# A change to a kernel

A Trainium2 kernel in raw Bass. Each change is traced through the code before it is run; then its result is given, and at the end why.

## The inputs

From the reference program:

~~~python
kernel_name = 'mk_gnn_resnorm_d4_gnn_r32_8bfa0f'
~~~

The reference program's inputs, by name, type and shape:

~~~text
x: float32 [3125, 64]
src: int32 [103125]
dst: int32 [103125]
edge_attr_32: float32 [103125, 32]
edge_weight: float32 [103125]
edge_weight1: float32 [103125, 1]
L0_gnn_W1: float32 [129, 64]
L0_gnn_b1: float32 [64]
L0_gnn_W2: float32 [64, 64]
L0_gnn_b2: float32 [64]
L1_gnn_We: float32 [32, 64]
L1_gnn_be: float32 [64]
L1_gnn_W1: float32 [64, 64]
L1_gnn_b1: float32 [64]
L1_gnn_W2: float32 [64, 64]
L1_gnn_b2: float32 [64]
L1_gnn_eps_gin: float32 []
L1_gnn_gamma: float32 [64]
L1_gnn_beta: float32 [64]
L2_gnn_layer_weights: float32 [4]
~~~

## The kernel

This version passes the check below. Parts that the changes do not touch are left out, as marked.

~~~python
from contextlib import ExitStack
import numpy as np
import concourse.bass as bass
from concourse import mybir
N, F, E, ED = 3125, 64, 103125, 32
P = 128
NB = -(-N // P)
NP = NB * P
SBE = 8 * P
NSB = -(-E // SBE)
EP = NSB * SBE
NT = EP // P
# ... lines 13 to 20 left out
CH = 512
NCH = N // CH
LASTW = 64
NCOL = NCH * CH + LASTW
# ... lines 25 to 29 left out
WQ = NWIN // 6
RES = 9
STR = NB - RES
# ... lines 33 to 37 left out
RING = 6
TURN_AT = 5
WTS, WTS1, WTSQ = 16 * 3, 16 * 3, 16 * 4
HALF = 96
# ... lines 42 to 45 left out
CORDER = [0, NCH] + list(range(1, NCH))
# ... lines 47 to 54 left out
WARM = 12
PER, SLICES, PARTS = 5 * P, 5, 3
GT = 2
TILES = ((6, 7), (6, 7))
PER2 = len(TILES[0]) + len(TILES[1])
TABW = PARTS * NB * F // 2
# ... lines 61 to 72 stand in the diff
class Signals:
    pass
def build(nc, x, src, dst, eattr, ew, ew1, W1_0, b1_0, W2_0, b2_0, We, be, W1_1, b1_1, W2_1, b2_1,
          eps_gin, gamma, beta, lw, xt, src_cols, out):
    f32, i32, bf16 = mybir.dt.float32, mybir.dt.int32, mybir.dt.bfloat16
    ALU, ACT, AX = mybir.AluOpType, mybir.ActivationFunctionType, mybir.AxisListType.X
    ds = bass.ds
    ctx = ExitStack()
    with ctx:
# ... lines 82 to 85 left out
        top = [0]
        def take(words):
            at = top[0]
            top[0] += words
            assert top[0] <= WORDS, (top[0], WORDS)
            return at
        def at(start, *shape, parts=P, part0=0):
            n = int(np.prod(shape))
            ap = arena[part0:part0 + parts, start:start + n]
            if len(shape) == 2:
                ap = ap.rearrange("p (a b) -> p a b", b=shape[1])
            if len(shape) == 3:
                ap = ap.rearrange("p (a b c) -> p a b c", b=shape[1], c=shape[2])
            return ap
        o_wres = take(RES * NCOL)
        o_w6 = take(STR * LASTW)
# ... lines 102 to 104 left out
        o_w2 = take(HALF)
# ... lines 106 to 108 left out
        o_l1 = take(4 * F + 3 * HALF)
        o_lo = top[0]
        Wres = at(o_wres, RES, NCOL)
        W6 = at(o_w6, STR, LASTW)
# ... lines 113 to 115 left out
        w2p = at(o_w2, HALF)
# ... lines 117 to 119 left out
        first = at(o_small + 1, 6, parts=WQ)
        wcols0 = at(o_small + 7, PW * WIN)
        first2 = at(o_small + 25, 2)
        flag = at(o_small + 27, 1, parts=1).bitcast(i32)
        worst = at(o_small + 28, 1, parts=1)
        onesM = ones.to_broadcast([P, P])
# ... lines 126 to 142 left out
        aggT = at(o_agg, NP)
# ... lines 144 to 146 left out
        X = at(o_tab, TABW).bitcast(bf16).rearrange("p (a s r f) -> p a s r f", a=SLICES, s=PARTS, f=F)
# ... lines 148 to 151 left out
        assert TABW + GT * (SLICES * P // 2 + 2 * P + NSB) + SLICES <= 3760 and NB * P == SLICES * PER
        G = at(o_g, 2, 8, FG)
        OH = at(o_oh, 2, 8, SPAN + 1)
        OHT = at(o_oht, 2, 4 * P, parts=2 * (SPAN + 1))
        QD = at(o_qd, 2, P, parts=2 * (SPAN + 1))
# ... lines 157 to 162 left out
        base_row = at(o_base, NSB, parts=1).bitcast(i32)
        idx = at(o_idx, 2, 8).bitcast(i32)
        lo_row = at(o_lorow, NWIN, parts=1).bitcast(i32)
        idxall = at(take(NCODE * 8), NCODE * 8).bitcast(i32)
        t = [o_wres]
        def tmp(words):
            a = t[0]
            t[0] += words
            assert t[0] <= o_iota
            return a
        dstN = at(tmp(SBE), SBE, parts=NROW).bitcast(i32)
        srcN = at(tmp(SBE), SBE, parts=NROW).bitcast(i32)
        ewN = at(tmp(SBE), SBE, parts=NROW)
        ew1N = at(tmp(SBE), SBE, parts=NSB)
        srcI = [at(tmp(SBE), SBE, parts=NROW).bitcast(i32) for _ in range(2)]
        rec = at(tmp(4 * SBE), SBE, 4, parts=NROW)
        dstF = at(tmp(SBE), SBE, parts=NROW)
        dstC = at(tmp(SBE), SBE, parts=NSB)
        bits = at(tmp(SBE), SBE, parts=NSB)
        over = at(tmp(6), 6, parts=NSB)
        bminD = at(tmp(NSB), NSB, parts=NSB)
        bB = at(tmp(NSB), NSB)
        starts = at(tmp(NWIN), NWIN, parts=NSB)
        above = at(tmp(NWIN), NWIN, parts=NSB)
        holds = at(tmp(NWIN), NWIN, parts=NSB)
        edges = at(tmp(2), 2, parts=NSB)
        below = at(tmp(CH), CH, parts=WQ)
        lohi = at(tmp(30), 30, parts=WQ)
# ... lines 191 to 194 left out
        srcT = at(tmp(GT * P), GT, P, parts=NCODE)
        hiT = at(tmp(GT * P), GT, P, parts=NCODE)
        codeT = at(tmp(GT * P), GT, P, parts=NCODE)
# ... lines 198 to 201 left out
        assert NCOL <= o_tab - o_alo and NCOL + 2 * P <= o_ew - o_g
        gen_row = at(o_agg, NCH * CH)
# ... lines 204 to 207 left out
        wcol = at(o_wrec + 8, 8)
        genOH = [at(o_alo + CH * b, CH) for b in range(2)]
        w1c = at(o_oh, F)
        lnA = at(o_alo, NB, F)
        lnB = at(o_alo + NB * F, NB, F)
        lnS = at(o_oht, 8, NB)
# ... lines 214 to 225 stand in the diff
        o_ring = take(RING * PIECE * CH)
# ... lines 227 to 232 stand in the diff
        post = at(take(4 * F), 4, F)
        nsc = at(take(12 * NB), 12, NB)
        lwt = at(take(16), 16)
        deg_str = at(take((NCH + 1) * STR), NCH + 1, STR)
        banks = [ctx.enter_context(nc.psum_tensor(f"bank{i}", [P, CH], f32)) for i in range(8)]
        psW = [banks[0][:, 0:NB * PAIR], banks[1][:, 0:NB * PAIR]]
# ... lines 239 to 253 left out
        d_w = dram("d_w", [P, NCH * CH // QC, STR, QC])
# ... lines 255 to 301 left out
        s.l1z = sem("l1z")
        s.ld_we = sem("ld_we")
        s.nc_v = sem("nc_v")
        s.nc_a = sem("nc_a")
        s.nc_t = sem("nc_t")
        s.ld_l1 = sem("ld_l1")
        s.ld_lw = sem("ld_lw")
        s.pc = [sem(f"pc{i}") for i in range(RING)]
# ... lines 310 to 329 left out
        def layer_signals(layer):
# ... lines 331 to 349 left out
            r.sel = sem(f"sel{layer}")
# ... lines 351 to 414 left out
        def _(sp):
# ... lines 416 to 427 left out
            def load_code(r, i, b):
                sp.wait_ge(r.soh, i)
                sp.dma_start(codes[:, b, :, :].rearrange("p z e -> p (z e)"), d_code[ds(i, 1), :].to_broadcast([P, GT * P])).then_inc(r.code[b], 16)
# ... lines 431 to 456 left out
            def ordered0():
                sp.dma_start(codes[:, 0, :, :].rearrange("p z e -> p (z e)"), d_code[0:1, :].to_broadcast([P, GT * P])).then_inc(R[0].code[0], 16)
# ... lines 459 to 470 left out
            def general0():
# ... lines 472 to 480 left out
                sp.dma_start(w1c, W1_0[2 * F:2 * F + 1, :].to_broadcast([P, F])).then_inc(s.gen_w1c, 16)
# ... lines 482 to 484 left out
            sp.wait_ge(s.l1z, 2)
            for o, i_ in ((w1n, W1_1), (w2n[0:F, 0:F], W2_1), (w2n[F:F + 1, 0:F], b2_1.rearrange("(o f) -> o f", o=1)),
                          (b1n, b1_1.rearrange("(f o) -> f o", o=1)),
                          (epsn, eps_gin.rearrange("(o k) -> o k", o=1).to_broadcast([P, 1])),
                          (gam, gamma.rearrange("(o f) -> o f", o=1).to_broadcast([P, F])),
                          (bet, beta.rearrange("(o f) -> o f", o=1).to_broadcast([P, F]))):
                sp.dma_start(o, i_).then_inc(s.ld_l1, 16)
            sp.wait_ge(s.nb_v, NB_WEBD)
            sp.wait_ge(s.l1z, 3)
            for j in range(4):
                sp.dma_start(WEBD[ED * j:ED * j + ED, F * j:F * j + F], We).then_inc(s.ld_we, 16)
            def ordered1():
                sp.dma_start(codes[:, 0, :, :].rearrange("p z e -> p (z e)"), d_code[0:1, :].to_broadcast([P, GT * P])).then_inc(R[1].code[0], 16)
# ... lines 498 to 501 left out
            def load_piece(j):
                c, part = j // NPC, j % NPC
                sp.dma_start(ring[:, j % RING, :].rearrange("p (q e) -> p q e", q=CH // QC),
                             d_w[:, c * (CH // QC):(c + 1) * (CH // QC), part * PIECE:(part + 1) * PIECE, :]
                             .rearrange("p q a e -> p q (a e)")).then_inc(s.pc[j % RING], 16)
            def piece_used(k, j):
                c, part = j // NPC, j % NPC
                if part == NPC - 1:
# ... lines 510 to 521 stand in the diff
                load_piece((j + RING) % NPIECE)
            with sp.Fori(1, KTOT - 1) as k:
                for j in range(NPIECE):
                    piece_used(k, j)
                    load_piece((j + RING) % NPIECE)
            for j in range(NPIECE - RING):
                piece_used(KTOT - 1, j)
                load_piece(j + RING)
            for t_, c in enumerate(CORDER):
                sp.wait_ge(s.nd_v, ND_GB + LN3_STEPS * (t_ + 1))
                if c < NCH:
                    sp.dma_start(out[CH * c:CH * c + CH, :].rearrange("(a p) f -> p a f", p=P), x2[:, 4 * c:4 * c + 4, :]).then_inc(s.st_out, 16)
# ... lines 534 to 537 left out
        def _(pool):
# ... lines 539 to 549 left out
            g.tensor_scalar(dstC, dstN[0:NSB, :], float(N - 1), None, ALU.min).then_inc(s.dst_c, 1)
            g.memset(at(o_qd, 2, P), 0.0).then_inc(s.clear, 1)
            g.iota(first, pattern=[[PAIR, 2], [STEP, PW]], base=0, channel_multiplier=2 * PAIR, allow_small_or_imprecise_dtypes=True).then_inc(s.consts, 1)
            g.iota(starts, pattern=[[PAIR, NPAIR], [STEP, PW]], base=0, channel_multiplier=0, allow_small_or_imprecise_dtypes=True).then_inc(s.consts, 1)
            g.iota(qtab0, pattern=[[P, SLICES]], base=0, channel_multiplier=1, allow_small_or_imprecise_dtypes=True).then_inc(s.consts, 1)
            g.iota(wcols0, pattern=[[STEP, PW], [1, WIN]], base=-PAIR, channel_multiplier=0, allow_small_or_imprecise_dtypes=True).then_inc(s.consts, 1)
# ... lines 556 to 562 stand in the diff
                pool.wait_ge(r.seg[b], h + 1)
                pool.nop(nofuse=True)
                for j in range(TILES[b][0]):
                    g.indirect_dma_start(G[:, b, j, 0:F], None, table,
                                         bass.IndirectOffsetOnAxis(ap=idx[:, b, j:j + 1], axis=0)).then_inc(r.g[b], 16)
            pool.wait_ge(s.flag, 1)
# ... lines 569 to 578 left out
                            g.indirect_dma_start(G[:, 1, j, 0:F], None, d_q,
                                                 bass.IndirectOffsetOnAxis(ap=idx[:, 1, j:j + 1], axis=0)).then_inc(r.m_g, 16)
            def general0():
                pool.wait_ge(s.st_q, 32)
                g.iota(iotaW, pattern=[[1, NP]], base=0, channel_multiplier=0, allow_small_or_imprecise_dtypes=True).then_inc(s.gen_iota, 1)
                general(R[0])
# ... lines 585 to 591 stand in the diff
            pool.wait_ge(s.l1z, 4)
            pool.wait_ge(s.st_t1, 16)
            def general1():
                general(R[1])
                pool.wait_ge(R[1].m_agg, (NCH + 1) * NSB + 1)
            def ordered1():
                edge_loop(pool, 1, superblock)
                for b in range(2):
# ... lines 600 to 608 stand in the diff
        def _(v):
            d = nc.vector
            start_rings(v, [s.pair_v, [s.pair_step]] + [x for r in R for x in (r.agg, r.add, [r.m_agg, r.soh])])
            V_IN = [0]
            def prep(ins):
                V_IN[0] += 1
# ... lines 615 to 620 left out
            assert V_IN[0] == V_DST
            v.wait_ge(s.ident, 3)
            line = dstF[0:NSB, :]
            prep(d.tensor_scalar(bminD, ident[0:NSB, 0:NSB], line[:, 0:1], None, ALU.mult))
            assert V_IN[0] == V_MIN
# ... lines 626 to 640 left out
            prep(d.tensor_reduce(over[:, 5:6], over[:, 0:5], AX, ALU.max))
            assert V_IN[0] == V_OVER
# ... lines 643 to 646 left out
            assert V_IN[0] == V_BASE
            v.wait_ge(s.bc_t, B_DST)
            for half in range(2):
                prep(d.tensor_tensor(rel.rearrange("p (i k) -> p k i", k=8)[:, 4 * half:4 * half + 4, :],
                                     banks[half][:, 0:4 * NSB].rearrange("p (k i) -> p k i", i=NSB),
                                     bB.unsqueeze(1).to_broadcast([P, 4, NSB]), ALU.subtract))
            assert V_IN[0] == V_REL
# ... lines 654 to 658 left out
            prep(d.scalar_tensor_tensor(codeT, hiT, float(-PER), srcT, ALU.mult, ALU.add))
            assert V_IN[0] == V_CODE
            v.wait_ge(s.bc_t, B_WORST)
            prep(d.tensor_reduce(worst, banks[7][0:1, 0:NSB], AX, ALU.max))
            assert V_IN[0] == V_WORST
# ... lines 664 to 676 left out
            def after(i):
                if i == 0:
                    low(d.scalar_tensor_tensor(edges[:, 0:1], ident[0:NSB, 0:1], -4096.0, line[:, 0:1], ALU.mult, ALU.add))
                    low(d.tensor_scalar(above, starts, edges[:, 0:1], None, ALU.is_gt))
                    low(d.scalar_tensor_tensor(holds, starts, edges[:, 1:2], above, ALU.is_le, ALU.mult))
                    assert V_LOW[0] == L_HOLDS
                    records()
                if i == 1:
                    v.wait_ge(s.low_t, 1)
                    low(d.tensor_copy(lohi[:, 0:6], banks[0][0:WQ, 0:6]))
                    assert V_LOW[0] == L_ROW0
                    for q in range(6):
                        for half in range(2):
                            v.wait_ge(s.low_t, 2 + 2 * q + half)
                            low(d.tensor_scalar(below, banks[half][0:WQ, :], first[:, q:q + 1], 0.0, ALU.is_lt, ALU.add,
                                                accum_out=lohi[:, 6 + 6 * half + q:7 + 6 * half + q]))
                if i == 2:
                    low(d.tensor_tensor(lohi[:, 18:24], lohi[:, 6:12], lohi[:, 12:18], ALU.add))
                    low(d.scalar_tensor_tensor(lohi[:, 18:24], lohi[:, 0:6], float(SBE), lohi[:, 18:24], ALU.mult, ALU.add))
# ... lines 696 to 713 left out
            def one_hots(r, i, h, b):
                v.wait_ge(r.seg[b], h + 1)
                d.tensor_tensor(OH[:, b, :, 0:SPAN],
                                rel[:, ds(8 * i, 8)].unsqueeze(2).to_broadcast([P, 8, SPAN]),
                                iotaP[:, 0:SPAN].unsqueeze(1).to_broadcast([P, 8, SPAN]), ALU.is_equal).then_inc(r.oh[b], 1)
                beside = OH[:, b][:, :, SPAN:SPAN + 1] if r is R[0] else G[:, b, :, F:F + 1]
                d.tensor_copy(beside, ewflat[:, ds(8 * i, 8)].unsqueeze(2)).then_inc(r.oh[b], 1)
            def source_one_hot(r, h, b):
                v.wait_ge(r.code[b], 16 * (h + 1))
                n = len(TILES[b])
                d.tensor_tensor(SOH[:, 0:n], codes[:, b, GT - n:GT].unsqueeze(2).to_broadcast([P, n, SLICES, P]),
                                qtab.unsqueeze(1).unsqueeze(3).to_broadcast([P, n, SLICES, P]), ALU.is_equal).then_inc(r.soh, 1)
            def select(r, i, h, b):
                for z, tile in enumerate(TILES[b]):
                    v.wait_ge(r.y, fetched(h, b) + z + 1)
                    d.scalar_tensor_tensor(psY[z], iota[:, 0:SLICES].unsqueeze(2).to_broadcast([P, SLICES, F]), hiS[:, tile - 8 + GT, ds(i, 1)], psY[z],
                                           ALU.is_equal, ALU.mult).then_inc(r.sel, 1)
                for z, tile in enumerate(TILES[b]):
                    v.wait_ge(r.sel, 2 * fetched(h, b) + z + 1)
                    d.tensor_reduce(G[:, b, tile, 0:F], psY[z].rearrange("p r f -> p f r"), AX, ALU.add).then_inc(r.sel, 1)
            def pair_low(k, kh, b):
                v.wait_ge(s.wrec[b], 16 * PW * (kh + 1))
                v.wait_ge(s.pair_t[b], kh + 1)
                w_ = wrec[:, b]
# ... lines 738 to 742 left out
                d.tensor_tensor(alo[:, b], bc(0, P), iotaP.unsqueeze(1).to_broadcast([P, PT, P]), ALU.is_equal).then_inc(s.pair_step, 1)
                d.tensor_tensor(hi1, bc(1, NB), iotaP[:, 0:NB].unsqueeze(1).to_broadcast([P, PT, NB]), ALU.is_equal).then_inc(s.pair_step, 1)
            def pair_outer(k, kh, b):
                w_ = wrec[:, b]
# ... lines 747 to 753 left out
                d.tensor_tensor(dsel, dsel, bc(3, WIN), ALU.mult).then_inc(s.pair_step, 1)
                v.wait_ge(s.pair_step, 5 * k + 5 + 1)
                d.tensor_tensor(outer[:, b].rearrange("p t (c j) -> p t c j", j=WIN),
                                hi1.unsqueeze(3).to_broadcast([P, PT, NB, WIN]),
                                dsel.unsqueeze(2).to_broadcast([P, PT, NB, WIN]), ALU.mult).then_inc(s.pair_v[b], 1)
            def superblock(r, i, h, b, k, kh, q, mb, qh, more):
# ... lines 760 to 762 left out
                v.wait_ge(r.sel, 2 * fetched(h, b) + 2 * len(TILES[b]))
# ... lines 764 to 792 left out
            def gen_block(n, resident):
# ... lines 794 to 796 left out
                with v.Fori(0, NT // 2) as h:
                    for b in range(2):
# ... lines 799 to 804 left out
                        d.scalar_tensor_tensor(gen_wn[b], gen_cur[b][:, 1:2], gen_n, gen_cur[b][:, 3:4], ALU.is_equal, ALU.mult).then_inc(s.gen_step, 1)
                        v.wait_ge(s.gen_step, steps * n + 4 * h + (2 * b + 4))
                        d.tensor_scalar(genA[b], iota, gen_cur[b][:, 0:1], gen_wn[b], ALU.is_equal, ALU.mult).then_inc(s.gen_op[b], 1)
            def general(r):
                steps = 5 if r is R[0] else 3
                with v.Fori(0, NSB) as i:
# ... lines 811 to 817 left out
                    if r is R[0]:
                        d.tensor_tensor(g0, g0, g1, ALU.add).then_inc(r.m_step, 1)
                        v.wait_ge(r.m_step, steps * i + 3)
                        d.tensor_tensor(g1, w1c.unsqueeze(1).to_broadcast([P, 8, F]), wcol.unsqueeze(2).to_broadcast([P, 8, F]), ALU.mult).then_inc(r.m_step, 1)
# ... lines 822 to 828 left out
                    def chunk(c, w_):
                        for k in range(8):
                            v.wait_ge(r.m_mm[k % 2], 4 * (NCH + 1) * i + 4 * c + (k // 2 + 1))
                            d.tensor_tensor(genOH[k % 2][:, 0:w_], iotaW[:, ds(CH * c, w_)], dcol[:, k:k + 1].to_broadcast([P, w_]),
# ... lines 833 to 836 left out
                        d.tensor_tensor(aggT[:, ds(CH * c, w_)], psSeg[:, 0:w_], aggT[:, ds(CH * c, w_)], ALU.add).then_inc(r.m_agg, 1)
                    chunks(v, chunk)
                v.wait_ge(r.m_agg, (NCH + 1) * NSB + 1)
            def general0():
# ... lines 841 to 849 left out
                d.memset(aggT, 0.0).then_inc(s.gen_clear, 1)
# ... lines 851 to 855 left out
            cnt = [0]
            def link(ins, name=None):
                cnt[0] += 1
                ins.then_inc(s.nb_v, 1)
                v.wait_ge(s.nb_v, cnt[0])
            def norm(link_, a_sem, a_at, y, tmp_, sc, out_):
                link_(d.tensor_reduce(sc[:, 0, :], y, AX, ALU.add))
                link_(d.tensor_scalar(sc[:, 1, :], sc[:, 0, :], -1.0 / F, None, ALU.mult))
                link_(d.tensor_tensor(y, y, sc[:, 1, :].unsqueeze(2).to_broadcast([P, NB, F]), ALU.add))
                v.wait_ge(a_sem, a_at)
                link_(d.tensor_reduce(sc[:, 2, :], tmp_, AX, ALU.add))
                link_(d.tensor_scalar(sc[:, 3, :], sc[:, 2, :], 1.0 / F, EPS, ALU.mult, ALU.add))
                v.wait_ge(a_sem, a_at + 1)
                link_(d.reciprocal(sc[:, 5, :], sc[:, 4, :]))
                link_(d.tensor_tensor(out_, y, sc[:, 5, :].unsqueeze(2).to_broadcast([P, NB, F]), ALU.mult))
            for g5 in range(5):
                v.wait_ge(s.nb_t, g5 + 1)
                v.wait_ge(s.ld_x, 16)
                link(d.tensor_tensor(lnA[:, 5 * g5:5 * g5 + 5, :], banks[g5][:, 0:5 * HALF].rearrange("p (a c) -> p a c", c=HALF)[:, :, 0:F],
                                     xa[:, 5 * g5:5 * g5 + 5, :], ALU.add))
            v.wait_ge(s.ld_l1, 7 * 16)
            link(d.tensor_scalar(epsn, epsn, 1.0, None, ALU.add))
            norm(link, s.nb_a, 1, lnA, lnB, lnS, xa)
            v.wait_ge(s.ld_wts, WTS)
            assert cnt[0] == NB_X1
            link(d.tensor_tensor(lnB, xa, beB.unsqueeze(1).to_broadcast([P, NB, F]), ALU.add))
            assert cnt[0] == NB_WEBD
            rests(1, lnB, rest1)
# ... lines 884 to 886 left out
            def ordered1():
# ... lines 888 to 891 left out
                v.wait_ge(s.l1z, 4)
                v.wait_ge(s.agg_i, 7)
                edge_loop(v, 1, superblock)
            def general1():
                v.wait_ge(s.l1z, 4)
                v.wait_ge(s.agg_i, 7)
                general(R[1])
            by_order(v, general1, ordered1)
            cnt[0] = 0
            def link2(ins):
# ... lines 902 to 969 stand in the diff
            link2(d.scalar_tensor_tensor(nsc[:, 8, :], nsc[:, 2, :], 0.0, nsc[:, 5, :], ALU.is_gt, ALU.mult))
            link2(d.tensor_scalar(nsc[:, 10, :], nsc[:, 8, :], 1.0 - ALPHA, None, ALU.mult))
# ... lines 972 to 977 stand in the diff
            assert cnt[0] == NC_X2
            first_xs(1)
            assert cnt[0] == NC_XS
            v.wait_ge(s.ld_lw, 16)
            cnt[0] = 0
            def link3(ins):
                cnt[0] += 1
                ins.then_inc(s.nd_v, 1)
                v.wait_ge(s.nd_v, cnt[0])
            def by_node(col, lo_=0, n=NB):
                return col[:, lo_:lo_ + n].unsqueeze(2).to_broadcast([P, n, F])
            link3(d.tensor_reduce(lwt[:, 4:5], lwt[:, 0:4], AX, ALU.max))
            link3(d.tensor_scalar(lwt[:, 5:6], lwt[:, 4:5], -1.0, None, ALU.mult))
            v.wait_ge(s.nd_a, 1)
            link3(d.tensor_reduce(lwt[:, 10:11], lwt[:, 6:10], AX, ALU.add))
            link3(d.reciprocal(lwt[:, 11:12], lwt[:, 10:11]))
            link3(d.tensor_scalar(lwt[:, 12:16], lwt[:, 6:10], lwt[:, 11:12], None, ALU.mult))
            link3(d.tensor_scalar(comb.rearrange("p a f -> p (a f)"), x2.rearrange("p a f -> p (a f)"), lwt[:, 12:13], None, ALU.mult))
            assert cnt[0] == ND_L2
            def sums(k, c):
                if not isinstance(k, int):
                    return
                if k == 0 and c == NCH:
                    d.tensor_reduce(deg_str[:, c, :], W6, AX, ALU.add).then_inc(s.deg_v, 1)
                elif k == 0:
                    for j in range(NPC * c, NPC * c + NPC):
                        v.wait_ge(s.pc[j % RING], 16 * (j // RING + 1))
                        part = (j % NPC) * PIECE
                        d.tensor_reduce(deg_str[:, c, part:part + PIECE],
                                        ring[:, j % RING, :].rearrange("p (q a e) -> p a q e", q=CH // QC, e=QC),
                                        mybir.AxisListType.XY, ALU.add).then_inc(s.deg_v, 1)
                elif k == 1:
                    for n in range(RES * CORDER.index(c) // NPOS, RES * (CORDER.index(c) + 1) // NPOS):
                        d.tensor_reduce(nsc[:, 1, n:n + 1], Wres[:, n, :], AX, ALU.add).then_inc(s.deg_v, 1)
            def post_chunks(k, old, new, steps):
                for t_, c in enumerate(CORDER):
# ... lines 1014 to 1023 left out
                    else:
                        d.tensor_tensor(y, prod[:, :, 0:F], old[:, lo_:lo_ + n, :], ALU.add).then_inc(s.post_v, 1)
# ... lines 1026 to 1028 left out
                    steps(k, t_, lo_, n, y, old, new)
            def step2(k, t_, lo_, n, y, old, new):
                d.tensor_tensor(y, y, by_node(dinv, lo_, n), ALU.mult).then_inc(s.post_v, 1)
                v.wait_ge(s.post_v, 3 * (NPOS * k + t_) + 3)
                cb = comb[:, lo_:lo_ + n, :]
                if k < K2 - 1:
                    d.tensor_tensor(new[:, lo_:lo_ + n, :], y, by_node(dinv, lo_, n), ALU.mult).then_inc(s.xs_v, 1)
                d.scalar_tensor_tensor(cb, y, lwt[:, 13 + k:14 + k], cb, ALU.mult, ALU.add).then_inc(s.comb_v, 1)
                if k == K2 - 1:
                    middle(t_, lo_, n)
            def norm_chunk(a_at, y, sq, lo_, n, out_):
                sc = nsc[:, :, lo_:lo_ + n]
                link3(d.tensor_reduce(sc[:, 0, :], y, AX, ALU.add))
                link3(d.tensor_scalar(sc[:, 1, :], sc[:, 0, :], -1.0 / F, None, ALU.mult))
                link3(d.tensor_tensor(y, y, by_node(nsc[:, 1, :], lo_, n), ALU.add))
                v.wait_ge(s.nd_a, a_at)
                link3(d.tensor_reduce(sc[:, 2, :], sq, AX, ALU.add))
                link3(d.tensor_scalar(sc[:, 3, :], sc[:, 2, :], 1.0 / F, EPS, ALU.mult, ALU.add))
                v.wait_ge(s.nd_a, a_at + 1)
                link3(d.reciprocal(sc[:, 5, :], sc[:, 4, :]))
                link3(d.tensor_tensor(out_, y, by_node(nsc[:, 5, :], lo_, n), ALU.mult))
            def middle(t_, lo_, n):
                assert cnt[0] == ND_LN2 + LN2_STEPS * t_
                cb, sq, xc = comb[:, lo_:lo_ + n, :], gb[:, lo_:lo_ + n, :], x2[:, lo_:lo_ + n, :]
                sc = nsc[:, :, lo_:lo_ + n]
                v.wait_ge(s.nd_a, NDA_LN2 + 4 * t_ + 1)
                link3(d.tensor_reduce(sc[:, 0, :], sq, AX, ALU.add))
                v.wait_ge(s.nd_a, NDA_LN2 + 4 * t_ + 2)
                link3(d.tensor_scalar(sc[:, 1, :], sc[:, 1, :], 1e-12, None, ALU.max))
                link3(d.reciprocal(sc[:, 2, :], sc[:, 1, :]))
                link3(d.tensor_tensor(cb, cb, by_node(nsc[:, 2, :], lo_, n), ALU.mult))
                link3(d.tensor_tensor(cb, cb, xc, ALU.add))
                norm_chunk(NDA_LN2 + 4 * t_ + 3, cb, sq, lo_, n, xc)
                d.tensor_tensor(xs[1][:, lo_:lo_ + n, :], xc, by_node(dout, lo_, n), ALU.mult).then_inc(s.xs_v, 1)
# ... lines 1063 to 1070 left out
            def step3(a):
                def step(k, t_, lo_, n, y, old, new):
                    d.tensor_tensor(y, y, by_node(a, lo_, n), ALU.mult).then_inc(s.post_v, 1)
# ... lines 1074 to 1080 left out
            v.wait_ge(s.deg_v, NPIECE + 1 + RES)
# ... lines 1082 to 1100 left out
        def _(act):
# ... lines 1102 to 1115 left out
            for q in range(2):
                act.dma_start(first2[0:1, q:q + 1], lw[0:1].rearrange("(o k) -> o k", o=1)).then_inc(s.stg[q], 16)
            for g4 in range(7):
                n = min(4, NB - 4 * g4)
                act.wait_ge(s.pq_t, g4 + 1)
                a.activation(PQ[:, 4 * g4:4 * g4 + n, :].rearrange("p a f -> p (a f)"), banks[2 + g4 % 2][:, 0:P * n], ACT.Copy).then_inc(s.pq_c, 1)
            def cast(z, from_):
                a.activation(X[:, :, z, :, :].rearrange("p a r f -> p r a f"), from_.rearrange("p (r a) f -> p r a f", a=SLICES),
                             ACT.Copy).then_inc(s.tab, 1)
# ... lines 1125 to 1130 left out
            for half in range(2):
                a.activation(ewall.rearrange("p i k -> p k i")[:, 4 * half:4 * half + 4, :],
                             banks[2 + half][:, 0:4 * NSB].rearrange("p (k i) -> p k i", i=NSB), ACT.Copy).then_inc(s.ew_c, 1)
            act.wait_ge(s.bc_t, B_HI)
            a.activation(hiS, banks[5][:, 0:GT * NSB].rearrange("p (z i) -> p z i", z=GT), ACT.Copy).then_inc(s.hi_c, 1)
# ... lines 1136 to 1144 left out
            a.activation(rec[:, :, 2], dstF, ACT.Copy).then_inc(s.rec_c, 1)
            act.wait_ge(s.ld_ew, 16)
            a.activation(rec[:, :, 3], ewN, ACT.Copy).then_inc(s.rec_c, 1)
            act.dma_start(xa, x.rearrange("(a p) f -> p a f", p=P)).then_inc(s.ld_x, 16)
            act.dma_start(beB, be.rearrange("(o f) -> o f", o=1).to_broadcast([P, F])).then_inc(s.ld_wts, 16)
            def product_copy(r, h, b):
                act.wait_ge(r.tr[b], h + 1 + 1)
                act.wait_ge(r.pre[b], h + 1)
                a.activation(OHT[:, b, :], psT[0:2 * (SPAN + 1), :], ACT.Copy).then_inc(r.trc[b], 1)
            def indices(r, i, b):
                a.activation(idx[:, b, :], idxall[:, ds(8 * i, 8)], ACT.Copy).then_inc(r.idx[b], 1)
            def superblock(r, i, h, b, k, kh, q, mb, qh, more):
# ... lines 1157 to 1164 left out
                if k is not None:
                    act.wait_ge(s.pair_t[b], kh + 1 + 1)
                    prod = psW[b].rearrange("p (c j) -> p c j", j=PAIR)
                    if q is not None:
                        act.wait_ge(s.stg[q], 16 * qh + 16)
                        a.activation(Wres[:, :, ds(PAIR * k, PAIR)], prod[:, 0:RES, :], ACT.Copy).then_inc(s.pair_e[b], 1)
                        a.activation(stage[:, q, :, ds(PAIR * mb, PAIR)], prod[:, RES:NB, :], ACT.Copy).then_inc(s.pair_e[b], 1)
                    else:
                        a.activation(Wres[:, :, PAIR * k:PAIR * k + PAIR], prod[:, 0:RES, :], ACT.Copy).then_inc(s.pair_e[b], 1)
                        a.activation(W6[:, :, PAIR * mb:PAIR * mb + PAIR], prod[:, RES:NB, :], ACT.Copy).then_inc(s.pair_e[b], 1)
# ... lines 1175 to 1181 left out
            def norm(v_sem, v_at, y, tmp_, sc, a_sem):
                act.wait_ge(v_sem, v_at)
                a.activation(tmp_, y, ACT.Square).then_inc(a_sem, 1)
                act.wait_ge(v_sem, v_at + 2)
                a.activation(sc[:, 4, :], sc[:, 3, :], ACT.Sqrt).then_inc(a_sem, 1)
# ... lines 1187 to 1203 left out
            def gen_block(n, resident):
                for b in range(2):
                    act.wait_ge(s.gen_mm[b], NT // 2 * n + (NT // 2 + 1))
                for c in range(NCH + 1):
                    if resident:
                        w_ = CH if c < NCH else LASTW
                        to = Wres[:, ds(n, 1), CH * c:CH * c + w_].rearrange("p o e -> p (o e)")
                        a.activation(to, banks[c][:, 0:w_], ACT.Copy).then_inc(s.gen_out, 1)
                    elif c < NCH:
                        a.activation(gen_row[:, CH * c:CH * c + CH], banks[c][:, :], ACT.Copy).then_inc(s.gen_out, 1)
                    else:
                        a.activation(W6[:, ds(n - RES, 1), :].rearrange("p o e -> p (o e)"), banks[c][:, 0:LASTW], ACT.Copy).then_inc(s.gen_out, 1)
                if not resident:
                    act.wait_ge(s.gen_out, (NCH + 1) * (n + 1) + 1)
                    act.dma_start(d_w[:, :, ds(n - RES, 1), :].rearrange("p q o e -> p q (o e)"),
                                  gen_row.rearrange("p (q e) -> p q e", e=QC)).then_inc(s.gen_st, 16)
                    act.wait_ge(s.gen_st, 16 * (n - RES + 1))
# ... lines 1221 to 1226 left out
            norm(s.nb_v, NB_Y + 4, lnA, lnB, lnS, s.nb_a)
            act.wait_ge(s.nb_v, NB_X1 + 1)
            act.dma_start(d_t1.rearrange("(a p) f -> p a f", p=P), lnB).then_inc(s.st_t1, 16)
            cast(0, lnB)
            def roots(from_, to):
                for g4 in range(from_, to):
                    w_ = min(CH, NP - CH * g4)
                    act.wait_ge(s.nb_t, 5 + g4 + 1)
                    a.activation(aggT[0:F, CH * g4:CH * g4 + w_], banks[ROOTB[g4]][0:F, 0:w_], ACT.Copy, scale=epsn[0:F, :]).then_inc(s.agg_i, 1)
            roots(0, 4)
            casts(1, rest1)
            roots(4, 7)
            by_order(act, lambda: act.nop(nofuse=True), lambda: ordered(1))
            def relu1(c):
                w_ = min(CH, NP - CH * c)
                act.wait_ge(s.nc_t, H1_AT[c])
                a.activation(h1T[0:F, CH * c:CH * c + w_], banks[c % 3][0:F, 0:w_], ACT.Relu, bias=b1n).then_inc(s.nc_a, 1)
# ... lines 1244 to 1254 stand in the diff
            relu1(5)
# ... lines 1256 to 1267 stand in the diff
            a.activation(lwt[:, 6:10], lwt[:, 0:4], ACT.Exp, bias=lwt[:, 5:6]).then_inc(s.nd_a, 1)
            def norm_chunk(v_at, t_):
                c = CORDER[t_]
                lo_, n = 4 * c, 4 if c < NCH else 1
                act.wait_ge(s.nd_v, v_at)
                a.activation(gb[:, lo_:lo_ + n, :], comb[:, lo_:lo_ + n, :], ACT.Square).then_inc(s.nd_a, 1)
                act.wait_ge(s.nd_v, v_at + 2)
                a.activation(nsc[:, 4, lo_:lo_ + n], nsc[:, 3, lo_:lo_ + n], ACT.Sqrt).then_inc(s.nd_a, 1)
            def middle(t_):
                c = CORDER[t_]
                lo_, n = 4 * c, 4 if c < NCH else 1
                act.wait_ge(s.comb_v, NPOS * (K2 - 1) + t_ + 1)
                a.activation(gb[:, lo_:lo_ + n, :], comb[:, lo_:lo_ + n, :], ACT.Square).then_inc(s.nd_a, 1)
                act.wait_ge(s.nd_v, ND_LN2 + LN2_STEPS * t_ + 1)
                a.activation(nsc[:, 1, lo_:lo_ + n], nsc[:, 0, lo_:lo_ + n], ACT.Sqrt).then_inc(s.nd_a, 1)
# ... lines 1283 to 1286 left out
            def product(k, after=None):
                for t_, c in enumerate(CORDER):
# ... lines 1289 to 1293 left out
                    if c < NCH:
                        a.activation(accS[:, t_ % 3, :], banks[t_ % 4][:, :], ACT.Copy).then_inc(s.acc_c, 1)
                    else:
                        a.activation(accL[:, 0:LASTW], banks[t_ % 4][:, 0:LASTW], ACT.Copy).then_inc(s.acc_c, 1)
# ... lines 1298 to 1300 left out
            a.activation(nsc[:, 9, :], nsc[:, 6, :], ACT.Sqrt).then_inc(s.nd_a, 1)
# ... lines 1302 to 1310 left out
        def _(pe):
# ... lines 1312 to 1429 left out
            def gen_block(n, resident):
                pe.wait_ge(s.gen_out, (NCH + 1) * n + 1)
                def tiles(h, first, last_):
                    for b in range(2):
                        pe.wait_ge(s.gen_op[b], NT * n + 2 * h + 2)
                        for c in range(NCH + 1):
                            w_ = CH if c < NCH else LASTW
                            last = t.matmul(banks[c][:, 0:w_], genA[b], genB[b][:, CH * c:CH * c + w_],
                                            start=first and b == 0, stop=last_ and b == 1)
# ... lines 1439 to 1443 left out
            def general(r):
                with pe.Fori(0, NSB) as i:
# ... lines 1446 to 1452 left out
                    def chunk(c, w_):
                        pe.wait_ge(r.m_agg, (NCH + 1) * i + c + 1)
                        for k in range(8):
                            pe.wait_ge(r.m_oh[k % 2], 4 * (NCH + 1) * i + 4 * c + (k // 2 + 1))
                            beside = ones if r is R[0] else wcol[:, k:k + 1]
                            t.matmul(psSeg[0:F, 0:w_], G[:, 0, k, 0:F], genOH[k % 2][:, 0:w_], start=k == 0, stop=k == 7)
                            t.matmul(psSeg[F:P, 0:w_], beside.to_broadcast([P, F]), genOH[k % 2][:, 0:w_],
# ... lines 1460 to 1473 left out
            for g5 in range(5):
                for n in range(5):
                    lo_ = P * (5 * g5 + n)
                    last = t.matmul(banks[g5][:, HALF * n:HALF * n + HALF], aggT[0:F + 1, lo_:lo_ + P], w2p[0:F + 1, :], start=True, stop=True)
# ... lines 1478 to 1489 left out
            def first_layer(c):
                w_ = min(CH, NP - CH * c)
                if c >= 3:
                    pe.wait_ge(s.nc_a, RELU_AT[c - 3])
                t.matmul(banks[c % 3][0:F, 0:w_], w1n, aggT[0:F, CH * c:CH * c + w_], start=True, stop=True).then_inc(s.nc_t, 1)
            def second_layer(g5):
# ... lines 1496 to 1506 stand in the diff
            first_layer(4)
            second_layer(2)
            first_layer(5)
# ... lines 1510 to 1519 stand in the diff
                    pe.wait_ge(s.xs_v, NPOS * k + t_ - 3)
                slot = t_ % NPOS
                c = CORDER[slot]
                for n in range(4 if c < NCH else 1):
                    left = accS[:, slot % 3, P * n:P * n + P] if c < NCH else accL
                    last = t.transpose(banks[4 + slot % 4][:, P * n:P * n + P], left, ident)
                last.then_inc(s.out_t, 1)
# ... lines 1527 to 1539 stand in the diff
                        if n == 20 and t_ == 0 and not first:
                            pe.wait_ge(s.xs_v, NPOS * k)
                        if n < RES:
                            right = Wres[:, n, CH * c:CH * c + w_]
                        elif c == NCH:
                            right = W6[:, n - RES, :]
                        else:
                            if (n - RES) % PIECE == 0:
                                pe.wait_ge(s.pc[piece % RING], 16 * (NPIECE // RING * k + piece // RING + 1))
                            right = ring[:, piece % RING, :].rearrange("p (q a e) -> p a q e", q=CH // QC, e=QC)[:, (n - RES) % PIECE, :, :]
                        if n < NB - 1:
                            last = t.matmul(banks[t_ % 4][F * (n % 2):F * (n % 2) + F, 0:w_], old[:, n, :], right, start=n < 2, stop=False)
                        else:
                            for g in range(2):
                                half = right[:, 2 * g:2 * g + 2, :] if c < NCH else right[:, LASTW // 2 * g:LASTW // 2 * g + LASTW // 2]
                                last = t.matmul(banks[t_ % 4][F * g:F * g + F, w_ // 2 * g:w_ // 2 * g + w_ // 2], old[:, n, :], half,
                                                start=False, stop=True)
                        if c < NCH and n < NB - 1 and n >= RES and (n - RES) % PIECE == PIECE - 1:
                            last.then_inc(s.pc_free, 1)
                        if n == (RES - 1 if t_ else TURN_AT) and not (t_ == 0 and first):
                            turn_chunk(k, t_ - 1)
                    last.then_inc(s.acc_t, 1)
                if last_:
                    turn_chunk(k, NPOS - 1)
            for k in range(K2):
                product(k, xs[k % 2], k == 0)
            product(K2, xs[1])
            with pe.Fori(0, (K3 - 2) // 2) as kk:
                for par in range(2):
                    product(2 * kk + (K2 + 1 + par), xs[par])
            product(KTOT - 1, xs[0], False, True)
# ... lines 1571 to 1604 left out
~~~

## The check

Each version is built for the chip and then run in the instruction-level simulator with its race detector on. The run must end, and the outputs must be finite and agree with the reference within bounds. A version can fail by a data race, a semaphore race, a deadlock, NaN or inf, wrong values, a read of memory that it has not written, or a refusal by the build. The simulator fills memory that was never written with NaN and refuses most reads of bytes that still belong to an earlier tile.

## Change 1, to the kernel above

~~~diff
--- before.py
+++ after.py
@@ -61,12 +61,13 @@
 NB_Y, NB_X1, NB_WEBD = 5, 13, 14
 ROOTB = (2, 3, 6, 4, 5, 0, 1)
 LNP = ((0, 10), (10, 15))
-H1_AT, H2_AT, NCT_DEG = (1, 2, 3, 5, 7, 9, 10), (4, 6, 8, 11, 12), 13
-RELU_AT, NCA_DEG = (1, 2, 3, 4, 5, 7, 8), 14
+H1_AT, H2_AT = (1, 2, 3, 5, 7, 9, 10), (4, 6, 8, 11, 12)
+RELU_AT, NCA_DEGC, NCA_DEG = (1, 2, 3, 4, 5, 7, 8), 15, 17
 H2_RELU = (2, 3, 4, 5, 8)
-SQ1, SD1, SQ2, SD2 = (7, 25), (9, 29), (16, 42), (27, 49)
-SQ1_A, SD1_A, SQ2_A, SD2_A = (6, 11), (9, 13), (10, 15), (12, 16)
-NC_DEG, NC_XSA, NC_X2, NC_XS = 33, 47, 51, 52
+SQ1, SD1, SQ2, SD2 = (7, 30), (11, 39), (18, 46), (24, 48)
+SQ1_A, SD1_A, SQ2_A, SD2_A = (6, 18), (9, 19), (10, 20), (16, 21)
+NC_DEG, NC_XSA, NC_X2, NC_XS = 27, 37, 50, 51
+DEGROW = 96
 ND_L2, ND_DOUT, ND_LN2, LN2_STEPS, LN3_STEPS = 6, 9, 12, 13, 8
 ND_GB = ND_LN2 + LN2_STEPS * NPOS + 1
 NDA_LN2, NDA_LN3 = 2, 2 + 4 * NPOS
@@ -214,12 +215,11 @@
         assert 2 * NB * F <= o_tab - o_alo
         h1T = at(o_tab, NP)
         w1n = at(o_l1, F, parts=F)
-        w2n = at(o_l1 + F, HALF, parts=F + 1)
+        w2n = at(o_l1 + F, HALF, parts=DEGROW + 1)
         b1n = at(o_l1 + F + HALF, 1, parts=F)
         epsn = at(o_l1 + F + HALF + 1, 1)
         gam = at(o_l1 + F + HALF + 2, F)
         bet = at(o_l1 + 2 * F + HALF + 2, F)
-        sel = at(o_l1 + 3 * F + HALF + 2, HALF)
         top[0] = o_lo
         x2 = at(take(NB * F), NB, F)
         assert o_lo == o_xa
@@ -227,6 +227,8 @@
         ring = at(o_ring, RING, PIECE * CH)
         xs = [at(take(NB * F), NB, F) for _ in range(2)]
         comb = at(take(NB * F), NB, F)
+        endA, endB = xs[1], comb
+        endS = at(top[0], 8, NB)
         gb = at(take(NB * F), NB, F)
         accS = at(take(3 * CH), 3, CH)
         accL = at(take(P), P)
@@ -510,12 +512,15 @@
                     sp.wait_ge(s.acc_t, NPOS * k + CORDER.index(c) + 1)
                 else:
                     sp.wait_ge(s.pc_free, (NPC - 1) * (NCH * k + c) + part + 1)
-            sp.wait_ge(s.nc_t, NCT_DEG)
-            for j in range(3):
+            sp.wait_ge(s.nc_t, 1)
+            for j in range(2, RING - 1):
                 load_piece(j)
-            sp.wait_ge(s.nc_v, NC_X2)
-            for j in range(3, RING):
+            sp.wait_ge(s.l1z, 6)
+            sp.wait_ge(s.nc_t, H1_AT[6])
+            for j in range(2):
                 load_piece(j)
+            sp.wait_ge(s.nc_t, H2_AT[4])
+            load_piece(RING - 1)
             for j in range(NPIECE):
                 piece_used(0, j)
                 sp.wait_ge(s.deg_v, j + 1 + (j >= NPC))
@@ -556,7 +561,8 @@
             g.memset(aggT, 0.0).then_inc(s.consts, 1)
             g.memset(at(o_l1, 4 * F + 3 * HALF), 0.0).then_inc(s.l1z, 1)
             pool.wait_ge(s.l1z, 1)
-            g.memset(sel[F:F + 1, 0:1], 1.0).then_inc(s.l1z, 1)
+            g.memset(w2n[DEGROW:DEGROW + 1, F:F + 1], 1.0).then_inc(s.l1z, 1)
+            pool.wait_ge(s.l1z, 2)
             def superblock(r, i, h, b, k, kh, q, mb, qh, more):
                 table = d_p if r is R[0] else d_t1
                 pool.wait_ge(r.idx[b], h + 1)
@@ -585,7 +591,6 @@
             pool.wait_ge(s.st_p, 32)
             by_order(pool, general0, lambda: edge_loop(pool, 0, superblock))
             pool.wait_ge(s.nb_t, 5)
-            pool.wait_ge(s.l1z, 2)
             g.memset(WEBD, 0.0).then_inc(s.l1z, 1)
             pool.wait_ge(s.l1z, 3)
             g.memset(aggT[F:P, :], 0.0).then_inc(s.l1z, 1)
@@ -600,9 +605,9 @@
                     pool.wait_ge(R[1].g[b], 16 * TILES[b][0] * (NSB // 2 + 1 - b))
                     pool.wait_ge(R[1].agg[b], NSB // 2 + 1 - b + 1)
             by_order(pool, general1, ordered1)
-            g.memset(h1T[F:F + 1, :], 1.0).then_inc(s.l1z, 1)
+            g.tensor_copy(h1T[DEGROW:DEGROW + 1, :], aggT[F:F + 1, :]).then_inc(s.l1z, 1)
             pool.wait_ge(s.ld_l1, 7 * 16)
-            pool.wait_ge(s.l1z, 5)
+            pool.wait_ge(s.l1z, 6)
             g.tensor_tensor(xa, xa, bet.unsqueeze(1).to_broadcast([P, NB, F]), ALU.add).then_inc(s.l1z, 1)
             g.memset(accL, 0.0).then_inc(s.consts, 1)
         @block.vector
@@ -902,68 +907,64 @@
                 cnt[0] += 1
                 ins.then_inc(s.nc_v, 1)
                 v.wait_ge(s.nc_v, cnt[0])
+            d.memset(h1T[F:DEGROW, :], 1.0).then_inc(s.l1z, 1)
             def leaky(g5):
                 v.wait_ge(s.nc_t, H2_AT[g5])
                 y2 = banks[3 + g5][:, 0:5 * HALF].rearrange("p (a c) -> p a c", c=HALF)[:, :, 0:F]
-                y = lnA[:, 5 * g5:5 * g5 + 5, :]
+                y = endA[:, 5 * g5:5 * g5 + 5, :]
                 link2(d.tensor_scalar(y, y2, 0.2, None, ALU.mult))
                 link2(d.tensor_tensor(y, y2, y, ALU.max))
             def centre(part_):
                 lo_, n = LNP[part_]
-                y, sc = lnA[:, lo_:lo_ + n, :], lnS[:, :, lo_:lo_ + n]
+                y, sc = endA[:, lo_:lo_ + n, :], endS[:, :, lo_:lo_ + n]
                 link2(d.tensor_reduce(sc[:, 0, :], y, AX, ALU.add))
                 link2(d.tensor_scalar(sc[:, 1, :], sc[:, 0, :], -1.0 / F, None, ALU.mult))
                 link2(d.tensor_tensor(y, y, sc[:, 1, :].unsqueeze(2).to_broadcast([P, n, F]), ALU.add))
             def variance(part_, a_at):
                 lo_, n = LNP[part_]
-                sc = lnS[:, :, lo_:lo_ + n]
+                sc = endS[:, :, lo_:lo_ + n]
                 v.wait_ge(s.nc_a, a_at)
-                link2(d.tensor_reduce(sc[:, 2, :], lnB[:, lo_:lo_ + n, :], AX, ALU.add))
+                link2(d.tensor_reduce(sc[:, 2, :], endB[:, lo_:lo_ + n, :], AX, ALU.add))
                 link2(d.tensor_scalar(sc[:, 3, :], sc[:, 2, :], 1.0 / F, EPS, ALU.mult, ALU.add))
             def scaled(part_, a_at, out_):
                 lo_, n = LNP[part_]
-                sc = lnS[:, :, lo_:lo_ + n]
+                sc = endS[:, :, lo_:lo_ + n]
                 v.wait_ge(s.nc_a, a_at)
                 link2(d.reciprocal(sc[:, 5, :], sc[:, 4, :]))
-                link2(d.tensor_tensor(out_[:, lo_:lo_ + n, :], lnA[:, lo_:lo_ + n, :], sc[:, 5, :].unsqueeze(2).to_broadcast([P, n, F]), ALU.mult))
+                link2(d.tensor_tensor(out_[:, lo_:lo_ + n, :], endA[:, lo_:lo_ + n, :], sc[:, 5, :].unsqueeze(2).to_broadcast([P, n, F]), ALU.mult))
             def residual(part_):
                 lo_, n = LNP[part_]
-                y, z = lnA[:, lo_:lo_ + n, :], lnB[:, lo_:lo_ + n, :]
+                y, z = endA[:, lo_:lo_ + n, :], endB[:, lo_:lo_ + n, :]
                 link2(d.tensor_tensor(z, z, gam.unsqueeze(1).to_broadcast([P, n, F]), ALU.mult))
-                v.wait_ge(s.l1z, 6)
+                v.wait_ge(s.l1z, 7)
                 link2(d.tensor_tensor(y, z, xa[:, lo_:lo_ + n, :], ALU.add))
                 centre(part_)
             def first_xs(part_):
                 lo_, n = LNP[part_]
                 link2(d.tensor_tensor(xs[0][:, lo_:lo_ + n, :], x2[:, lo_:lo_ + n, :],
                                       nsc[:, 7, lo_:lo_ + n].unsqueeze(2).to_broadcast([P, n, F]), ALU.mult))
-            for g5 in range(2):
-                leaky(g5)
+            leaky(0)
+            leaky(1)
             centre(0)
             assert cnt[0] == SQ1[0]
+            leaky(2)
             variance(0, SQ1_A[0])
             assert cnt[0] == SD1[0]
-            scaled(0, SD1_A[0], lnB)
+            scaled(0, SD1_A[0], endB)
             residual(0)
             assert cnt[0] == SQ2[0]
-            for g5 in range(2, 5):
-                leaky(g5)
-            centre(1)
-            assert cnt[0] == SQ1[1]
+            leaky(3)
+            leaky(4)
             variance(0, SQ2_A[0])
             assert cnt[0] == SD2[0]
-            variance(1, SQ1_A[1])
-            assert cnt[0] == SD1[1]
-            v.wait_ge(s.nc_t, NCT_DEG)
-            link2(d.tensor_copy(nsc[:, 0, :], banks[0][:, 0:NB]))
+            v.wait_ge(s.nc_a, NCA_DEGC)
             link2(d.tensor_scalar(nsc[:, 2, :], nsc[:, 0, :], 1.0, None, ALU.add))
             link2(d.tensor_scalar(nsc[:, 4, :], nsc[:, 0, :], TINY, None, ALU.max))
             link2(d.tensor_scalar(nsc[:, 5, :], nsc[:, 2, :], TINY, None, ALU.max))
             assert cnt[0] == NC_DEG
+            centre(1)
+            assert cnt[0] == SQ1[1]
             scaled(0, SD2_A[0], x2)
-            scaled(1, SD1_A[1], lnB)
-            residual(1)
-            assert cnt[0] == SQ2[1]
             v.wait_ge(s.nc_a, NCA_DEG)
             link2(d.reciprocal(nsc[:, 4:6, :], nsc[:, 7:9, :]))
             link2(d.scalar_tensor_tensor(nsc[:, 7, :], nsc[:, 0, :], 0.0, nsc[:, 4, :], ALU.is_gt, ALU.mult))
@@ -972,6 +973,11 @@
             dinv, dout, a_last, a_mid = nsc[:, 7, :], nsc[:, 9, :], nsc[:, 10, :], nsc[:, 11, :]
             first_xs(0)
             assert cnt[0] == NC_XSA
+            variance(1, SQ1_A[1])
+            assert cnt[0] == SD1[1]
+            scaled(1, SD1_A[1], endB)
+            residual(1)
+            assert cnt[0] == SQ2[1]
             variance(1, SQ2_A[1])
             assert cnt[0] == SD2[1]
             scaled(1, SD2_A[1], x2)
@@ -1244,11 +1250,11 @@
             def square(part_, v_at):
                 lo_, n = LNP[part_]
                 act.wait_ge(s.nc_v, v_at)
-                a.activation(lnB[:, lo_:lo_ + n, :], lnA[:, lo_:lo_ + n, :], ACT.Square).then_inc(s.nc_a, 1)
+                a.activation(endB[:, lo_:lo_ + n, :], endA[:, lo_:lo_ + n, :], ACT.Square).then_inc(s.nc_a, 1)
             def root(part_, v_at):
                 lo_, n = LNP[part_]
                 act.wait_ge(s.nc_v, v_at)
-                a.activation(lnS[:, 4, lo_:lo_ + n], lnS[:, 3, lo_:lo_ + n], ACT.Sqrt).then_inc(s.nc_a, 1)
+                a.activation(endS[:, 4, lo_:lo_ + n], endS[:, 3, lo_:lo_ + n], ACT.Sqrt).then_inc(s.nc_a, 1)
             for c in range(5):
                 relu1(c)
             square(0, SQ1[0])
@@ -1256,12 +1262,16 @@
             relu1(6)
             root(0, SD1[0])
             square(0, SQ2[0])
+            for g5 in range(5):
+                act.wait_ge(s.nc_t, H2_AT[g5])
+                a.activation(nsc[:, 0, 5 * g5:5 * g5 + 5].unsqueeze(2), banks[3 + g5][:, 0:5 * HALF].rearrange("p (a c) -> p a c", c=HALF)[:, :, F:F + 1],
+                             ACT.Copy).then_inc(s.nc_a, 1)
+            root(0, SD2[0])
+            act.wait_ge(s.nc_v, NC_DEG)
+            a.activation(nsc[:, 7:9, :], nsc[:, 4:6, :], ACT.Sqrt).then_inc(s.nc_a, 1)
+            act.dma_start(lwt[:, 0:4], lw.rearrange("(o k) -> o k", o=1).to_broadcast([P, 4])).then_inc(s.ld_lw, 16)
             square(1, SQ1[1])
-            root(0, SD2[0])
             root(1, SD1[1])
-            act.wait_ge(s.nc_v, NC_DEG)
-            act.dma_start(lwt[:, 0:4], lw.rearrange("(o k) -> o k", o=1).to_broadcast([P, 4])).then_inc(s.ld_lw, 16)
-            a.activation(nsc[:, 7:9, :], nsc[:, 4:6, :], ACT.Sqrt).then_inc(s.nc_a, 1)
             square(1, SQ2[1])
             root(1, SD2[1])
             act.wait_ge(s.nd_v, 2)
@@ -1496,11 +1506,11 @@
                 pe.wait_ge(s.nc_a, H2_RELU[g5])
                 for n in range(5):
                     lo_ = P * (5 * g5 + n)
-                    last = t.matmul(banks[3 + g5][:, HALF * n:HALF * n + HALF], h1T[0:F + 1, lo_:lo_ + P], w2n, start=True, stop=True)
+                    last = t.matmul(banks[3 + g5][:, HALF * n:HALF * n + HALF], h1T[0:DEGROW + 1, lo_:lo_ + P], w2n, start=True, stop=True)
                 last.then_inc(s.nc_t, 1)
             for c in range(3):
                 first_layer(c)
-            pe.wait_ge(s.l1z, 5)
+            pe.wait_ge(s.l1z, 6)
             second_layer(0)
             first_layer(3)
             second_layer(1)
@@ -1510,10 +1520,6 @@
             first_layer(6)
             second_layer(3)
             second_layer(4)
-            pe.wait_ge(s.nc_a, RELU_AT[6])
-            for n in range(NB):
-                last = t.matmul(banks[0][:, n:n + 1], aggT[:, P * n:P * n + P], sel[:, 0:1], start=True, stop=True)
-            last.then_inc(s.nc_t, 1)
             def turn_chunk(k, t_):
                 pe.wait_ge(s.acc_c, NPOS * k + t_ + 1)
                 if t_ >= 4 or t_ < 0:
@@ -1527,13 +1533,21 @@
             def product(k, old, first=False, last_=False):
                 if not first:
                     pe.wait_ge(s.xs_v, NPOS * k - 2)
+                if first:
+                    pe.wait_ge(s.nc_v, NC_XSA)
+                    for t_, c in enumerate(CORDER[:4]):
+                        w_ = CH if c < NCH else LASTW
+                        for n in range(RES):
+                            t.matmul(banks[t_][F * (n % 2):F * (n % 2) + F, 0:w_], old[:, n, :], Wres[:, n, CH * c:CH * c + w_],
+                                     start=n < 2, stop=False)
+                    pe.wait_ge(s.nc_v, NC_XS)
                 for t_, c in enumerate(CORDER):
                     w_ = CH if c < NCH else LASTW
                     if t_ >= 4:
                         pe.wait_ge(s.acc_c, NPOS * k + t_ - 3)
-                    for n in range(NB):
-                        if first and t_ == 0 and n in (0, LNP[1][0]):
-                            pe.wait_ge(s.nc_v, NC_XS if n else NC_XSA)
+                    if first and 0 < t_ < 4:
+                        turn_chunk(k, t_ - 1)
+                    for n in range(RES if first and t_ < 4 else 0, NB):
                         piece = NPC * c + (n - RES) // PIECE
                         if n == 16 and t_ == 0 and not first:
                             pe.wait_ge(s.xs_v, NPOS * k - 1)
~~~

### Trace

1. Diff, in order.
- Constants: NCT_DEG goes, NCA_DEGC=15, NCA_DEG=17, DEGROW=96; SQ/SD/NC tables renumbered.
- w2n grows to 97 partitions; `sel` goes. endA=xs[1], endB=comb, endS at gb's first 200 words.
- SP: slots 2,3,4 load at nc_t 1; slots 0,1 at l1z 6 and nc_t 10; slot 5 at nc_t 12.
- Pool: 1.0 to w2n[96,64]; copy aggT[64] to h1T[96]; l1z waits 5 to 6.
- Vector: memset h1T[64:96]; lnA/lnB/lnS become end*; order changed; degree copy removed; residual waits l1z 7.
- ScalarE: five degree copies from banks 3..7, order changed.
- PE: second layer K=97, the `sel` matmuls with their RELU_AT[6] wait removed, first product split over banks 0..3.

2. l1z count. Pool: the o_l1 memset gives 1, the w2n memset 2, WEBD 3, aggT[F:P] 4. Vector runs `v.wait_ge(s.l1z, 4)` in both branches before its h1T memset, so its increment cannot satisfy an earlier threshold. That memset and Pool's `g.tensor_copy` make 6 in either order, and nothing waits for 5. Pool's xa add waits for 6 and makes 7; residual waits for 7. No threshold can be met by a different set.

3. Does the degree come out the same? The old bank 0 column was aggT times a `sel` holding only row 64, so aggT[64]. Now h1T[96]=aggT[64] and w2n[96,64]=1. Column 64 of w2n is otherwise zero (the o_l1 memset; the DMAs write columns 0:64 only). Rows 65..95 of h1T are 1.0 against zero weights, row 64 is 1.0 against b2, row 96 has zero weights in columns 0:64. Both products are right. All 97 rows have a writer: relu 0..63, Vector 64..95, Pool 96. PE waits `s.l1z, 6` before `second_layer(0)`.

4. Is aggT[64] final when Pool copies it? In general mode Pool waits for m_agg (NCH+1)*NSB+1. In ordered mode it waits for agg[b] 52 and 51, which with the ring start of 1 is 51+50=101=NSB increments. The line that makes those increments is left out.

5. The h1T memset over X. X's readers on PE are the matmuls behind r.y, and every `select` waits for r.y. The ScalarE casts precede the seventh `roots` activation in a strict FIFO queue, and Vector waits agg_i 7. Closed as far as printed.

6. nc_t: f0 f1 f2 = 1,2,3; s0 4; f3 5; s1 6; f4 7; s2 8; f5 9; f6 10; s3 11; s4 12. This matches H1_AT and H2_AT.

7. nc_a: relu0..4 = 1..5; square 6; relu5 7; relu6 8; root 9; square 10; degree copies 11..15; root(0) 16; nsc Sqrt 17; square(1) 18; root 19; square 20; root 21. SQ1_A=(6,18), SD1_A=(9,19), SQ2_A=(10,20), SD2_A=(16,21), 15 and 17 agree.

8. nc_v: leaky0, leaky1 4; centre 7; leaky2 9; variance 11; scaled 13; residual 18; leaky3, leaky4 22; variance 24; three degree steps 27; centre(1) 30; scaled 32; reciprocal 33; nsc7 34; nsc8 35; nsc10 36; first_xs 37; variance 39; scaled 41; residual 46; variance 48; scaled 50; first_xs 51. Every assert holds.

9. Deadlock? ScalarE's copies need nc_t 12, which needs only relu6 (nc_a 8), issued earlier. root(0) needs nc_v 24, which Vector reaches with nc_a 10. Vector's wait for 15 comes after its 24; the nsc Sqrt needs 27, given before Vector waits for 17. root(1) needs 39, which Vector reaches with nc_a 18. No cycle.

10. x2 aliases xa. Part 0 of x2 is written after residual(0) has read that part, part 1 after residual(1). Pool's whole-xa add precedes both through l1z 7. comb, xs[1] and gb get their later uses after NC_XS, so endB, endA and endS are dead by then.

11. First product. NC_XSA=37 makes xs[0] nodes 0..9 ready; the early part reads n=0..8. It opens two accumulations per bank 0..3, with `start=n < 2` on separate partition halves, hence separate quadrants. Readers of those banks: relu on 0..2 and leaky(0) plus a degree copy on 3, all before nc_a 17, which Vector waited for before 37. Then n=9..24 continue without start. turn_chunk(0..2) runs at the head of t_=1..3; the call at n==8 cannot repeat there since n starts at 9; t_=4..6 call it at n==8. Slots 0..2 are each turned once, and slot 3 at t_=4. Transposes use banks 4..7, whose leaky and degree reads are over.

12. Shared bank reads. After nc_v 18 Vector runs leaky(3), leaky(4) on banks 6,7, while ScalarE copies column 64 of banks 3..7 behind nc_t only. Banks 3..5 are finished on Vector. Banks 6 and 7 can be read by both engines at once. The Trainium skill's PSUM page says that two engines in one bank and quadrant collide on the chip, reads against reads included. No written byte is unordered: both readers wait for PE's nc_t, and PE rewrites later. Whether the simulator's detector counts two reads is not shown, so this stays an open risk.

13. Ring slots. PE's last aggT read is nc_t 10 and Pool's is l1z 6; both guard slots 0,1. h1T's last read is nc_t 12, guarding slot 5. Slots 2..4 at nc_t 1 assume only layer-1 scratch there, which is why lnA and lnB moved. o_agg, o_alo and o_tab are left out, so slot 4 against h1T, and xs[1] against h1T, cannot be computed. Three separate guards suit a layout worked out for that purpose.

14. Legality. Vector memset starts at partition 64 for 32; Pool's single-partition copy starts at 64 and 96, both in SBUF; ScalarE reads PSUM as fp32; K=97 is within 128.

15. Weighing. Counts, values and dependencies close. The riskiest new access is ScalarE's degree read of banks 6,7 beside leaky; its data order is closed by `act.wait_ge(s.nc_t, H2_AT[g5])`, and only a read-against-read bank check would refuse it. The second risk is the unseen layout. The forecast is a pass.

Verdict before the run: it passes the check (chance of passing: 68 in 100).

### Result

The version failed with a data race.

~~~text
PsumBankConflict: PSUM bank conflict (core 0): DVE READ(bank6) and the earlier Activation READ(bank6) both use PSUM bank 6, partitions 0-31, and nothing orders them: the earlier instruction is Activation instruction #981 and engine DVE is only synchronized with Activation instructions through #976.
Prior Instruction I-6197 : ACT Activation wait:S[nc_t]>=11 out=[dt.float32@arena_set+52741:[[53200, 128], [1, 5]]] in=[dt.float32@bank6_set+64:[[512, 128], [96, 5]], 0, 1, 0] func=ActivationFunctionType.Copy  update:S[nc_a]++1
Current Instruction I-4293 : DVE TensorScalarPtr wait:S[nc_t]>=11 out=[dt.float32@arena_set+46966:[[53200, 128], [1, 320]]] in=[dt.float32@bank6_set:[[512, 128], [96, 5], [1, 64]], 0.2] op0=AluOpType.mult reverse0=False op1=AluOpType.bypass reverse1=False apply_transpose=False is_tensor_scalar_addr=False is_scalar_tensor_tensor=False is_tensor_tensor_scan=False negate_second_output=False  update:S[nc_v]++1
~~~

## Trying a fix

Step 12 found it: #981 is ScalarE's bank 6 degree copy, I-4293 is leaky(3)'s first read, both behind only nc_t 11; DVE is ordered through #976. Bank 7 has the same slip. ScalarE must wait for leaky's nc_v counts, 20 and 22.

~~~diff
--- before.py
+++ after.py
@@ -1265,4 +1265,5 @@
             for g5 in range(5):
                 act.wait_ge(s.nc_t, H2_AT[g5])
+                act.wait_ge(s.nc_v, SQ2[0] + 2 * max(0, g5 - 2))
                 a.activation(nsc[:, 0, 5 * g5:5 * g5 + 5].unsqueeze(2), banks[3 + g5][:, 0:5 * HALF].rearrange("p (a c) -> p a c", c=HALF)[:, :, F:F + 1],
                              ACT.Copy).then_inc(s.nc_a, 1)
~~~

The waits are 18 for banks 3 to 5, whose leaky reads end by nc_v 9, then 20 and 22 for banks 6 and 7. Vector reaches 22 needing only nc_t 12 and earlier nc_a counts, and asks for nc_a 15 after 24, so no cycle forms. No increment is added and every table stands. The remaining risk is a later fault hidden so far, in the reordered first product or the unseen layout. Chance of passing: 83 in 100.

The patched version passed the check.

The run confirms that ordering the bank 6 and 7 copies after `leaky` clears the conflict; the patched version was not run on a chip. It cures the fault, giving up the overlap of each of those two copies with the `leaky` reads of its own bank. "both behind only nc_t 11" is false: ScalarE's earlier `square(0, SQ2[0])` waits for nc_v 18. "must wait" is too strong: Vector could wait for the copies' nc_a counts before `leaky(3)` and `leaky(4)`. "needing only" omits l1z 7.

## Why change 1 failed

PSUM has to be guarded with semaphores by bank and quadrant: two engines that read one at the same time collide, even on disjoint columns, as the Trainium skill's PSUM page states. Before the change the degree went through bank 0, and Vector was the one reader of the second layer's results, so there was no second reader to order. The same page reports error 1004 and wrong read data for overlapping reads, so the failing version could give wrong values on a chip.

The trace in hindsight. Step 12 found the exact pair and the rule, then left it as "an open risk" because "Whether the simulator's detector counts two reads is not shown". Step 15 turned that into a pass. Step 12's "behind nc_t only" is false: `square(0, SQ2[0])`, ahead of the copies in ScalarE's queue, waits for nc_v 18, and that count, like the earlier wait for nc_v 11 in `root(0, SD1[0])`, puts the copies of banks 3 to 5 after `leaky`. The check's failure list names data races without saying whether two reads of a PSUM bank count, but step 12 already had the rule that reads collide with reads. Asking only whether a written byte was unordered was not enough for PSUM.

Step 15's claim that dependencies close was therefore false. Step 9's "needs only relu6 (nc_a 8)" is false too, since PE also waits for l1z 6 before `second_layer(0)`; no cycle follows from it. Step 13 also ended weakly: "Three separate guards suit a layout worked out for that purpose" rests on intent, since the offsets are not all printed; the patched version's pass bears the layout out, not that reasoning. The recounts of nc_t, nc_a, nc_v and l1z in steps 2 and 6 to 8 hold.

To carry over. When a change makes a second engine read or write a PSUM bank and quadrant that another engine also reads or writes, look for a semaphore wait that orders the two accesses; a wait earlier in the same engine's queue can do so, as for banks 3 to 5. A shared wait on the producer releases both and orders neither, and disjoint columns do not help.
